# A change to a kernel

A Trainium2 kernel in raw Bass. Each change is traced through the code before it is run; then its result is given, and at the end why.

## The inputs

From the reference program:

~~~python
kernel_name = 'mk_xattn_ffn_d1_seqx_r2_6088c4'
~~~

The reference program's inputs, by name, type and shape:

~~~text
x: float32 [2, 2048, 512]
ctx_1024: float32 [2, 128, 512]
mask_Bx1xSxS2_fk0: float32 [2, 1, 2048, 128]
L0_xattn_wq_w: float32 [512, 512]
L0_xattn_wq_b: float32 [512]
L0_xattn_wk_w: float32 [512, 512]
L0_xattn_wk_b: float32 [512]
L0_xattn_wv_w: float32 [512, 512]
L0_xattn_wv_b: float32 [512]
L0_xattn_wo_w: float32 [512, 512]
L0_xattn_wo_b: float32 [512]
L0_ffn_w_freq_real: float32 [512, 512]
L0_ffn_w_freq_imag: float32 [512, 512]
L0_ffn_bias: float32 [512]
~~~

## The kernel

This version passes the check below. Parts that the changes do not touch are left out, as marked.

~~~python
from contextlib import ExitStack
import concourse.bass as bass
from concourse import mybir
ALU = mybir.AluOpType
ACT = mybir.ActivationFunctionType
AX = mybir.AxisListType
F32 = mybir.dt.float32
F32R = mybir.dt.float32r
F16 = mybir.dt.float16
D = 512
NB = 2
S = 2048
KEYS = 128
# ... lines 14 to 20 stand in the diff
NX = 7
NM = 4
NT = 2
NZ = 3
NO = 8
SQ = 8.0
# ... lines 27 to 45 stand in the diff
            0: [("WO", c - 2, 0)],
            1: [("WO", c - 2, 1)],
            2: [("FF", c - 3, 0)],
# ... lines 49 to 55 stand in the diff
        lates = list(range(base + len(mid), len(fills)))
        items = []
        if 0 <= v - 2 < NS:
            items += [("PT", v - 2, 0), ("PT", v - 2, 1)]
        items += [("G", n) for n in mids]
        if 0 <= v + 1 < NS:
            items += [("S", v + 1, 0), ("S", v + 1, 1)]
        if 0 <= v - 3 < NS:
            items += [("PV", v - 3)]
# ... lines 65 to 83 stand in the diff
            return stack.enter_context(nc.semaphore(name))
        base = 16512
        top = nc.sbuf_usable_end
        stack.enter_context(nc.sbuf_tensor("arena", [128, (top - base) // 4 - 16], F32))
        pos = [base]
        def sb(name, shape, dt, where=None):
            n = 2 if dt == F16 else 4
            for s in shape[1:]:
                n *= s
            n = (n + 31) // 32 * 32
            a = pos[0] if where is None else where
            if where is None:
                pos[0] += n
            assert a + n <= top, (name, a + n, top)
            return nc.alloc_sbuf_tensor_at(name, shape, dt, offset=a), a
        xs, _ = sb("xs", [128, NX, 2, D], F32)
        xtr, _ = sb("xtr", [128, NT, 4, CH], F32)
        xth, _ = sb("xth", [128, 2, 4, CH], F16)
        xtl, _ = sb("xtl", [128, 2, 4, CH], F16)
        srow, _ = sb("srow", [128, 2, CH], F16)
        wz, _ = sb("wz", [128, D], F16)
        stok, _ = sb("stok", [128, 2, 2, 128], F32)
        wqh, _ = sb("wqh", [128, 4, D], F16)
        wql, _ = sb("wql", [128, 4, D], F16)
        woh, _ = sb("woh", [128, 4, D], F16)
# ... lines 109 to 115 stand in the diff
        vs, _ = sb("vs", [128, NB, D], F32)
        ident, _ = sb("ident", [128, 128], F32)
        ms, _ = sb("ms", [128, NM, 2, KEYS], F32)
        zs, _ = sb("zs", [128, NZ, 2, 4, KEYS], F32)
        pt, a_pt = sb("pt", [128, 2, 4, CH], F32)
        rec, a_rec = sb("rec", [128, 2, CH], F32)
        rzb, _ = sb("rzb", [128, 2, 8, 32], F32)
        cn, a_cn = sb("cn", [128, 2, CH], F32)
        ch, a_ch = sb("ch", [128, 2, 4, CH], F16)
        cl, a_cl = sb("cl", [128, 2, 4, CH], F16)
        x1, a_x1 = sb("x1", [128, NO, D], F32)
        x1nh, _ = sb("x1nh", [128, 2, D], F16)
        x1nl, _ = sb("x1nl", [128, 2, D], F16)
        x1h, _ = sb("x1h", [128, 2, 4, 128], F16)
        x1l, _ = sb("x1l", [128, 2, 4, 128], F16)
        mh, _ = sb("mh", [128, 4, D], F16)
        ml, _ = sb("ml", [128, 4, D], F16)
        assert pos[0] == a_x1 + 32768
        tb, _ = sb("tb", [128, 4, D], F32)
        bob, _ = sb("bob", [128, D], F32)
        bfb, _ = sb("bfb", [128, D], F32)
        selh, _ = sb("selh", [128, 128], F16)
        selb, _ = sb("selb", [128, 128], F32)
        bkc, _ = sb("bkc", [128, 4], F32)
        half, _ = sb("half", [128, 2, 2], F32)
        st1, _ = sb("st1", [128, 2, 6], F32)
        ag1, _ = sb("ag1", [128, 2, 2, 2], F32)
        ve1, _ = sb("ve1", [128, 2], F32)
        rs1, _ = sb("rs1", [128, 4, 2], F32)
        h16, _ = sb("h16", [128, 2, 2], F16)
        st2, _ = sb("st2", [128, 2, 6], F32)
        ag2, _ = sb("ag2", [128, 2, 2], F32)
        ve2, _ = sb("ve2", [128, 2], F32)
        rs2, _ = sb("rs2", [128, NO], F32)
        stu, _ = sb("stu", [128, 6], F32)
        agu, _ = sb("agu", [128, 2], F32)
        nmin, _ = sb("nmin", [128, 4, 8], F32)
        nbias, _ = sb("nbias", [128, 4, 8], F32)
        zsum, _ = sb("zsum", [128, 4, 8], F32)
        rz, _ = sb("rz", [128, 4, 8], F32)
        us, a_us = sb("us", [128, 4, D], F32)
# ... lines 157 to 163 stand in the diff
        kl, _ = sb("kl", [128, 4, NB, KEYS], F16)
        lp, _ = sb("lp", [128, 16, 512], F32, a_x1)
        wqs, _ = sb("wqs", [128, 4, D], F32, a_us)
        wos, _ = sb("wos", [128, 4, D], F32, a_wv)
        bank = [stack.enter_context(nc.psum_tensor(f"bank{i}", [128, 512], F32)) for i in range(8)]
        A, PB, CX, G = bank[0:2], bank[2:4], bank[4], bank[5:8]
        d_x = [sem(f"d_x{i}") for i in range(NX)]
        d_m = [sem(f"d_m{i}") for i in range(NM)]
        d_q = [sem(f"d_q{i}") for i in range(2)]
        d_o = [sem(f"d_o{i}") for i in range(NO)]
# ... lines 174 to 180 stand in the diff
        g_done, sc_done, pt_done, pv_done = (sem(n) for n in ("g_done", "sc_done", "pt_done", "pv_done"))
        g_hi, ex_done, pt_copied, ch_done = (sem(n) for n in ("g_hi", "ex_done", "pt_copied", "ch_done"))
        w_hi, rc_done = sem("w_hi"), sem("rc_done")
        h1_done, h2_done, st_done, wz_hi = (sem(n) for n in ("h1_done", "h2_done", "st_done", "wz_hi"))
        g_free, tt_done, eq_done, mn_done = (sem(n) for n in ("g_free", "tt_done", "eq_done", "mn_done"))
        rz_done, cn_done, s1_done, a1_done, s2_done, a2_done, w_lo = (
            sem(n) for n in ("rz_done", "cn_done", "s1_done", "a1_done", "s2_done", "a2_done", "w_lo"))
        u_done, wz_lo, l0_done = sem("u_done"), sem("wz_lo"), sem("l0_done")
        p_l1, p_l2, p_zero = (sem(n) for n in ("p_l1", "p_l2", "p_zero"))
        p_const, p_ms, p_nb, p_cl, p_st, p_xb, p_r2, p_x1b, p_sm, p_l, p_rz = (
            sem(n) for n in ("p_const", "p_ms", "p_nb", "p_cl", "p_st", "p_xb", "p_r2", "p_x1b", "p_sm", "p_l", "p_rz"))
        hi_count = {}
        for n, f in enumerate(fills):
            if f[0] in ("Q", "M", "K", "W1"):
                hi_count[n] = len(hi_count) + 1
# ... lines 196 to 200 left out
        def w_view(w):
            return w.rearrange("(k p) n -> p k n", p=128)
        def stack_head(eng, c, j):
# ... lines 204 to 219 stand in the diff
            def load_x(c):
                if c >= NX:
                    sp.wait_ge(g_free, at["WO", c - NX, 1] + 1)
                sp.dma_start(xs[:, c % NX], x_d[:, c]).then_inc(d_x[c % NX], 16)
            def load_xt(c):
                if c == NT:
                    sp.wait_ge(l0_done, 1)
                elif c > NT:
                    sp.wait_ge(p_l1, c - NT)
                sp.dma_start(xtr[:, c % NT], xt[:, c]).then_inc(d_xt[c % NT], 16)
            def load_mask(c):
                if c >= NM:
                    sp.wait_ge(tt_done, 2 * (4 * (c - NM) + 3) + 2)
                sp.dma_start(ms[:, c % NM], m_d[:, c]).then_inc(d_m[c % NM], 16)
            def stack_q(c):
# ... lines 235 to 241 stand in the diff
                sp.wait_ge(p_l2, n + 1)
                if c >= 1:
                    sp.wait_ge(g_done, at["FF", c - 1, t] + 1)
                for src, dst in ((x1nh, x1h), (x1nl, x1l)):
                    sp.dma_start_transpose(dst[:, t], src[:, t]).then_inc(d_t2[t], 16)
            def store(c, t):
                n = tile_of(c, t)
                sp.wait_ge(g_free, at["FF", c, t] + 1)
# ... lines 250 to 314 stand in the diff
        def _(pe):
            def split_mm(o, pairs):
                mm = []
                for (h, l), (m, n) in pairs:
                    mm += [(h, m), (h, n), (l, m)]
                for i, (a, b) in enumerate(mm):
                    last = pe.matmul(o, a, b, start=(i == 0), stop=(i == len(mm) - 1))
                return last
            def full_mm(o, pairs):
                for i, (a, b) in enumerate(pairs):
                    last = pe.matmul(o, a, b, start=(i == 0), stop=(i == len(pairs) - 1))
                return last
# ... lines 327 to 331 left out
            def fill(n):
                kind, c, *rest = fills[n]
                f = rest[0] if rest else 0
                o = G[n % 3]
                if n >= 3:
                    pe.wait_ge(g_free, n - 2)
                if kind == "CT":
                    if c == 0:
                        pe.wait_ge(d_eye, 16)
                        pe.wait_ge(d_cx, 16)
                    for k in range(4):
# ... lines 343 to 352 stand in the diff
                    last = full_mm(o[:], [(selh[:], w[:, k, :]) for w in (wqh, wql) for k in range(4)] + [(selb[:], bqb[:])])
                elif kind == "ST":
# ... lines 355 to 361 stand in the diff
                    u, dt = divmod(c, 2)
                    pairs = []
                    for part in range(2):
                        for k in range(2):
                            lhs = lp[:, 4 * (2 * u + part), 256 * k + 128 * dt:256 * k + 128 * dt + 128]
                            pairs.append((lhs, tb[:, 2 * part + k, :]))
                    last = full_mm(o[:], pairs)
                elif kind == "M":
                    pe.wait_ge(g_free, at["U", 3] + 1)
# ... lines 371 to 388 stand in the diff
                    pe.wait_ge(w_lo, 4)
                    pe.wait_ge(ch_done, 4 * c + 4)
                    pe.wait_ge(p_cl, 4 * c + 4)
                    g = slice(128 * f, 128 * f + 128)
                    last = split_mm(o[:], [((ch[:, c % 2, k, g], cl[:, c % 2, k, g]), (woh[:, k, :], wol[:, k, :]))
                                           for k in range(4)])
                elif kind == "FF":
                    pe.wait_ge(g_free, at["M", 3] + 1)
                    pe.wait_ge(d_t2[f], 32 * (c + 1))
                    last = split_mm(o[:], [((x1h[:, f, k, :], x1l[:, f, k, :]), (mh[:, k, :], ml[:, k, :]))
                                           for k in range(4)])
                last.then_inc(g_done, 1)
# ... lines 401 to 412 stand in the diff
                last.then_inc(sc_done, 1)
            def turn(s, f):
                n = 2 * s + f
                pe.wait_ge(ex_done, s + 1)
                if n >= 2:
                    pe.wait_ge(pt_copied, n - 1)
                for i in range(2):
                    for t in range(2):
                        a = 256 * i + 128 * t
                        last = pe.transpose(PB[f][:, a:a + 128], zs[:, s % NZ, t, 2 * f + i, :], ident[:])
                last.then_inc(pt_done, 1)
            def weigh(s):
                c, g = divmod(s, 4)
                b = c // (NC // NB)
                pe.wait_ge(pt_copied, 2 * s + 2)
                if s >= 1:
                    pe.wait_ge(cn_done, s)
                else:
                    pe.wait_ge(g_free, at["V", 0] + 1)
                pe.wait_ge(p_rz, s + 1)
                for t in range(2):
                    pe.transpose(CX[:, 256 + 128 * t:384 + 128 * t],
                                 rzb[:, s % 2, 4 * t:4 * t + 4, :], ident[:])
                for j in range(4):
                    h = 32 * (4 * g + j)
# ... lines 438 to 453 stand in the diff
                if c == 0:
                    act.wait_ge(p_zero, 2)
                return act.copy(srow[0:64, c % 2], src[0:64, 256:512])
            def hi(n):
                kind, c, *rest = fills[n]
                if kind == "ST":
                    act.wait_ge(g_done, n + 1)
                    stat_copy(G[n % 3], c).then_inc(st_done, 1)
                if n not in hi_count:
                    return
                f = rest[0] if rest else 0
                src = G[n % 3]
                act.wait_ge(g_done, n + 1)
                if kind == "M":
                    last = act.activation(mh[:, c, :], src[:], ACT.Identity, scale=SO)
# ... lines 469 to 484 stand in the diff
                act.wait_ge(d_xt[c % NT], 16 * (c // NT + 1))
                if c >= 2:
                    act.wait_ge(g_done, at["Q", c - 2, 3] + 1)
                act.copy(xth[:, c % 2], xtr[:, c % NT]).then_inc(h1_done, 1)
            def norm_hi2(c, t):
                n = tile_of(c, t)
                act.wait_ge(g_free, at["WO", c, t] + 1)
# ... lines 492 to 494 left out
            def exps(s, t):
                if t == 0:
                    act.wait_ge(p_nb, s + 1)
                for j in range(4):
                    z = zs[:, s % NZ, t, j, :]
                    i = 4 * t + j
                    last = act.activation(z, z, ACT.Exp, bias=nbias[:, s % 4, i:i + 1], scale=-NEG,
                                          accum_out=zsum[:, s % 4, i:i + 1])
                if t == 1:
                    last.then_inc(ex_done, 1)
# ... lines 505 to 512 left out
            def ctx_hi(s):
                c, g = divmod(s, 4)
                act.wait_ge(cn_done, s + 1)
# ... lines 516 to 530 stand in the diff
                    copy_rec(v - 4)
                if 0 <= v - 1 < NS:
                    exps(v - 1, 0)
                if 0 <= v - 2 < NS:
                    copy_pt(v - 2, 0)
                    copy_pt(v - 2, 1)
                if 0 <= v - 1 < NS:
                    exps(v - 1, 1)
                if 0 <= v - 4 < NS:
                    ctx_hi(v - 4)
                for n in held + mids:
                    hi(n)
                if r == 1 and 0 <= c - 2 < NC:
# ... lines 544 to 558 stand in the diff
                kind, c, *rest = fills[n]
                f = rest[0] if rest else 0
                src = G[n % 3]
                if n in hi_count:
                    dve.wait_ge(g_hi, hi_count[n])
                elif kind == "ST":
                    dve.wait_ge(st_done, c + 1)
# ... lines 566 to 572 stand in the diff
                elif kind == "U":
                    dve.bn_stats(stu[:], src[:]).then_inc(u_done, 1)
# ... lines 575 to 577 left out
                    last = dve.tensor_scalar(us[:, c, :], src[:], agu[:, 0:1], 1.0 / D, ALU.subtract, ALU.mult)
                elif kind == "M":
# ... lines 580 to 589 stand in the diff
                    dve.wait_ge(wz_lo, 1)
                    dve.engine_nop().then_inc(g_free, 1)
                    return
                elif kind == "ST":
                    dve.engine_nop().then_inc(g_free, 1)
                    return
                elif kind == "Q":
                    last = dve.tensor_tensor(ql[:, c % 2, f, :], src[:, 0:256], qh[:, c % 2, f, :], ALU.subtract)
                elif kind == "WO":
# ... lines 599 to 609 left out
                last.then_inc(g_free, 1)
            def mask_mul(s, t):
                n = 2 * s + t
                c = s // 4
                dve.wait_ge(sc_done, n + 1)
                dve.wait_ge(p_ms, c + 1)
                if t == 0 and s >= NZ:
                    dve.wait_ge(pt_done, 2 * (s - NZ) + 2)
                dve.tensor_tensor(zs[:, s % NZ, t], A[n % 2][:].rearrange("p (h k) -> p h k", h=4),
                                  ms[:, c % NM, t, :].unsqueeze(1).broadcast_to([128, 4, KEYS]),
                                  ALU.mult).then_inc(tt_done, 1)
            def zero_to_neg(s):
                z = zs[:, s % NZ].rearrange("p t h k -> p (t h k)")
                dve.wait_ge(tt_done, 2 * s + 2)
                dve.scalar_tensor_tensor(out=z, in0=z, scalar=0.0, in1=z, op0=ALU.is_equal,
                                         op1=ALU.subtract).then_inc(eq_done, 1)
            def least(s):
                dve.wait_ge(eq_done, s + 1)
                dve.tensor_reduce(nmin[:, s % 4, :], zs[:, s % NZ].rearrange("p t h k -> p (t h) k"),
                                  AX.X, ALU.min).then_inc(mn_done, 1)
# ... lines 630 to 632 left out
            def ctx_norm(s):
# ... lines 634 to 636 left out
                dve.tensor_tensor(cn[:, s % 2, :], CX[:, 0:256], rec[:, s % 2, :], ALU.mult).then_inc(cn_done, 1)
            def split_lo0():
                dve.wait_ge(h1_done, 1)
                dve.tensor_tensor(xtl[:, 0], xtr[:, 0], xth[:, 0], ALU.subtract).then_inc(l0_done, 1)
            def stats1(c, t):
# ... lines 642 to 648 left out
                dve.bn_stats(st1[:, t, :], xs[:, c % NX, t, :]).then_inc(s1_done, 1)
            def mean1(c, t):
# ... lines 651 to 656 stand in the diff
                if n >= 2:
                    dve.wait_ge(p_r2, n - 1)
                dve.bn_stats(st2[:, t, :], x1[:, n % NO, :]).then_inc(s2_done, 1)
            def mean2(c, t):
# ... lines 661 to 680 stand in the diff
                if 0 <= v < NS:
                    zero_to_neg(v)
                if 0 <= v - 4 < NS:
                    ctx_norm(v - 4)
                if 0 <= v < NS:
                    least(v)
# ... lines 687 to 693 stand in the diff
                    tasks.append((stats2, mean2, c - 2, 1))
                for stats, _, *ct in tasks:
                    stats(*ct)
                if 0 <= v - 2 < NS:
                    recip(v - 2)
                for _, mean, *ct in tasks:
                    mean(*ct)
                if v in (6, 7):
                    k = slice(2 * (v - 6), 2 * (v - 6) + 2)
                    dve.wait_ge(w_hi, 3)
                    dve.scalar_tensor_tensor(out=wol[:, k], in0=wos[:, k], scalar=SO, in1=woh[:, k],
                                             op0=ALU.mult, op1=ALU.subtract).then_inc(w_lo, 1)
        @block.gpsimd
        def _(pool):
# ... lines 708 to 712 left out
            def stat_cols(c):
                pool.wait_ge(a1_done, 2 * c + 2)
                a = ag1[:, c % 2]
                step(pool.tensor_scalar(ve1[:], a[:, :, 1], EPS, None, ALU.add))
                if c >= 4:
                    pool.wait_ge(p_ms, c - 3)
                pool.tensor_tensor(rs1[:, c % 4], ve1[:], half[:, 0], ALU.pow)
                step(pool.tensor_tensor(a[:, :, 1], ve1[:], half[:, 1], ALU.pow))
                step(pool.tensor_copy(h16[:], a))
                if c >= 2:
                    pool.wait_ge(st_done, c - 1)
                z = stok[:, c % 2, :, 0:64].rearrange("p t (u w) -> p t u w", u=2)[:, :, :, 0:2]
                step(pool.tensor_copy(z, h16[:].unsqueeze(2).broadcast_to([128, 2, 2, 2])))
                pool.tensor_tensor(stok[:, c % 2, :, 2:4], a, h16[:], ALU.subtract).then_inc(p_st, 1)
            def split_lo(c):
                pool.wait_ge(h1_done, c + 1)
                pool.tensor_tensor(xtl[:, c % 2], xtr[:, c % NT], xth[:, c % 2], ALU.subtract).then_inc(p_l1, 1)
            def add_bo(c, t):
                if c == 0 and t == 0:
                    pool.wait_ge(d_bb, 2 * 16)
                pool.wait_ge(a1_done, 2 * c + t + 1)
                z = xs[:, c % NX, t, :]
                pool.tensor_tensor(z, z, bob[:], ALU.add).then_inc(p_xb, 1)
            def rstd2(c, t):
# ... lines 737 to 739 left out
                if n >= NO:
                    pool.wait_ge(g_free, at["FF", (n - NO) // 2, t] + 1)
                pool.tensor_tensor(rs2[:, n % NO:n % NO + 1], ve2[:, t:t + 1], half[:, 0, 0:1], ALU.pow).then_inc(p_r2, 1)
            def norm_lo2(c, t):
                n = tile_of(c, t)
                pool.wait_ge(h2_done, n + 1)
                pool.tensor_tensor(x1nl[:, t], x1[:, n % NO, :], x1nh[:, t], ALU.subtract).then_inc(p_l2, 1)
            def add_bf(c, t):
# ... lines 748 to 752 left out
                pool.tensor_tensor(z, z, bfb[:], ALU.add).then_inc(p_x1b, 1)
            def scale_mask(c):
                pool.wait_ge(d_m[c % NM], 16 * (c // NM + 1))
                pool.wait_ge(p_st, c + 1)
                for t in range(2):
                    z = ms[:, c % NM, t]
                    last = pool.tensor_scalar(z, z, rs1[:, c % 4, t:t + 1], MASK_SCALE, ALU.mult, ALU.mult)
                last.then_inc(p_ms, 1)
            def bias(s):
                pool.wait_ge(mn_done, s + 1)
                if s >= 4:
                    pool.wait_ge(ex_done, s - 3)
                pool.tensor_scalar(nbias[:, s % 4, :], nmin[:, s % 4, :], NEG, None, ALU.mult).then_inc(p_nb, 1)
            def spread(s):
# ... lines 767 to 769 left out
                pool.tensor_copy(rzb[:, s % 2], rz[:, s % 4, :].unsqueeze(2).broadcast_to([128, 8, 32])).then_inc(p_rz, 1)
            def ctx_lo(s):
                c, g = divmod(s, 4)
                pool.wait_ge(ch_done, s + 1)
                pool.tensor_tensor(cl[:, c % 2, g, :], cn[:, s % 2, :], ch[:, c % 2, g, :],
                                   ALU.subtract).then_inc(p_cl, 1)
            def fold(q):
                o1, o2 = ((ALU.add, ALU.add), (ALU.subtract, ALU.add),
                          (ALU.add, ALU.subtract), (ALU.subtract, ALU.subtract))[q]
                pool.wait_ge(d_lp[q], 16)
                for i, (a, b, o) in enumerate(((0, 1, o1), (2, 3, o1), (0, 2, o2))):
                    if i == 2:
                        pool.wait_ge(p_l, 3 * q + 2)
                    a, b = 4 * q + a, 4 * q + b
                    pool.tensor_tensor(lp[:, a, :], lp[:, a, :], lp[:, b, :], o).then_inc(p_l, 1)
            pool.memset(half[:, 0], -0.5).then_inc(p_const, 1)
# ... lines 786 to 801 stand in the diff
                    add_bf(c - 3, 0)
                    add_bf(c - 3, 1)
                if r == 1 and 0 <= c - 2 < NC:
                    rstd2(c - 2, 0)
                if r == 2 and 0 <= c - 2 < NC:
                    rstd2(c - 2, 1)
# ... lines 808 to 829 stand in the diff
    n = D // 2
    k = np.arange(n)
    p, q = k, (D - k) % D
# ... lines 833 to 847 left out
    parts = np.stack([m.reshape(2, 128, n).transpose(1, 0, 2).reshape(128, 2 * n) for m in l1 + l2 + l3 + l4], 1)
    return np.ascontiguousarray(parts)
def select_rows():
    import numpy as np
    sums, pick = np.zeros((128, 128), np.float16), np.zeros((128, 128), np.float32)
    sums[:, [0, 2, 32]] = -1.0
    pick[0, [1, 3, 33]] = SQ
# ... lines 855 to 864 left out
def kernel(x, ctx_1024, mask_Bx1xSxS2_fk0, L0_xattn_wq_w, L0_xattn_wq_b, L0_xattn_wk_w, L0_xattn_wk_b,
# ... lines 866 to 881 left out
    args = [nc.dram_tensor(n, a.shape, mybir.dt.from_np(a.dtype), kind="ExternalInput").ap()
            for n, a in arrays.items()]
    args.append(nc.dram_tensor("out_0", (NB, S, D), F32, kind="ExternalOutput").ap())
# ... lines 885 to 887 left out
~~~

## The check

Each version is built for the chip and then run in the instruction-level simulator with its race detector on. The run must end, and the outputs must be finite and agree with the reference within bounds. A version can fail by a data race, a semaphore race, a deadlock, NaN or inf, wrong values, a read of memory that it has not written, or a refusal by the build. The simulator fills memory that was never written with NaN and refuses most reads of bytes that still belong to an earlier tile.

## Change 1, to the kernel above

~~~diff
--- before.py
+++ after.py
@@ -14,7 +14,7 @@
 CH = 256
 NC = NB * S // CH
 NS = 4 * NC
-V0, V1 = -11, NS + 16
+V0, V1 = 2, NS + 16
 NEG = 1e9
 MASK_SCALE = 1e-9 / 32.0 ** 0.5 / 8.0
 EPS = 1e-5
@@ -27,19 +27,22 @@
 SO = 16.0
 def plan():
     fills, slots, held = [], {}, []
+    lead = [("CT", 0), ("CT", 1), ("K", 0), ("K", 1), ("ST", 0), ("W1", 0), ("Q", 0, 0), ("Q", 0, 1), ("S", 0),
+            ("Q", 0, 2), ("Q", 0, 3), ("S", 1), ("ST", 1), ("Q", 1, 0), ("Q", 1, 1), ("Q", 1, 2), ("S", 2),
+            ("Q", 1, 3)]
+    front = []
+    for f in lead:
+        if f[0] == "S":
+            front += [("S", f[1], 0), ("S", f[1], 1)]
+        else:
+            front.append(("G", len(fills)))
+            fills.append(f)
     early = {
-        -10: [("CT", 0)],
-        -9: [("K", 0)],
-        -8: [("W1", 0), ("ST", 0)],
-        -7: [("Q", 0, 0), ("Q", 0, 1)],
-        -6: [("Q", 0, 2), ("Q", 0, 3)],
-        -5: [("ST", 1), ("V", 0)],
-        -4: [("Q", 1, 0), ("Q", 1, 1)],
-        0: [("Q", 1, 2), ("Q", 1, 3), ("ST", 2)],
-        1: [("CT", 1), ("K", 1)], 2: [("V", 1)],
-        3: [("U", 0)], 4: [("U", 1)], 5: [("U", 2)], 6: [("U", 3)],
-        7: [("M", 0)], 9: [("M", 1)], 10: [("M", 2)], 11: [("M", 3)],
+        2: [("V", 0), ("ST", 2)], 3: [("V", 1)],
+        4: [("U", 0)], 5: [("U", 1)], 6: [("U", 2)], 7: [("U", 3)],
+        8: [("M", 0)], 9: [("M", 1)], 10: [("M", 2)], 11: [("M", 3)],
     }
+    queries = {2: [(2, 0), (2, 1)], 3: [(2, 2)], 4: [(2, 3), (3, 0)], 5: [(3, 1), (3, 2)]}
     for v in range(V0, V1):
         c, r = divmod(v, 4)
         mid = {
@@ -49,7 +52,7 @@
             3: [("FF", c - 3, 1)],
         }[r]
         mid = [f for f in mid if 0 <= f[1] < NC] + early.get(v, [])
-        late = [f for f in [("Q", c + 2, r)] if 2 <= f[1] < NC]
+        late = [("Q",) + f for f in queries.get(v, [divmod(v + 9, 4)]) if f[0] < NC]
         base = len(fills)
         fills += mid + late
         mids = list(range(base, base + len(mid)))
@@ -65,19 +68,19 @@
         items += [("G", n) for n in lates]
         slots[v] = (items, held, mids)
         held = lates
-    return fills, slots
+    return fills, front, slots
 def stats_slot(c, t):
-    return (-10, -7, -4)[c] if c < 3 else 4 * (c - 4) + 2 + t
+    return 4 * (c - 4) + 2 + t
 def small_slot(c):
-    return (-9, -6, -3)[c] if c < 3 else 4 * (c - 3)
+    return 2 if c == 3 else 4 * (c - 3)
 def hi_slot(c):
-    return (-10, -6, -3)[c] if c < 3 else 4 * (c - 3)
+    return 2 if c == 3 else 5 if c == 4 else 4 * (c - 3)
 def lo_slot(c):
-    return (-8, -5, -2)[c] if c < 3 else 4 * (c - 3) + 3
-def bo_slot(c, t):
-    return c + 1 if c < 3 else 4 * (c - 3) + 2 if t == 0 else 4 * (c - 2)
+    return 3 if c == 3 else 4 * (c - 3) + 2
+def bo_slot(c):
+    return c + 5 if c < 5 else 4 * (c - 3) + 3
 def build(nc, x, xt, ctx_in, mask, wq, bq, wk, bk, wv, bv, wo, bo, lparts, tables, bf, eye, sums, pick, out):
-    fills, slots = plan()
+    fills, front, slots = plan()
     at = {f: n for n, f in enumerate(fills)}
     with ExitStack() as stack:
         def sem(name):
@@ -109,7 +112,7 @@
         wol, _ = sb("wol", [128, 4, D], F16)
         qh, _ = sb("qh", [128, 2, 4, CH], F16)
         ql, _ = sb("ql", [128, 2, 4, CH], F16)
-        qs0, _ = sb("qs0", [128, 4, 4, CH], F16)
+        qs0, a_qs = sb("qs0", [128, 4, 4, CH], F16)
         qs1, _ = sb("qs1", [128, 4, 4, CH], F16)
         qs = [qs0, qs1]
         ks, _ = sb("ks", [128, 4, 4, NB, KEYS], F16)
@@ -157,7 +160,9 @@
         wvs, a_wv = sb("wvs", [128, 4, D], F32)
         wks, _ = sb("wks", [128, 4, D], F32, a_pt)
         cxs, _ = sb("cxs", [128, NB, D], F32, a_ch)
-        cxt, _ = sb("cxt", [128, NB, 4, KEYS], F32, a_cl)
+        cxt, _ = sb("cxt", [128, 4, NB, KEYS], F32, a_cl)
+        kbd, _ = sb("kbd", [128, 2, 4, 4, KEYS], F16, a_qs)
+        kbz, _ = sb("kbz", [128, 2048], F32, a_qs)
         bvb, _ = sb("bvb", [128, D], F32, a_cn)
         bqb, _ = sb("bqb", [128, D], F32, a_rec)
         kh, _ = sb("kh", [128, 4, NB, KEYS], F16)
@@ -174,7 +179,7 @@
         d_eye, d_cx, d_wk, d_wv, d_wo, d_bb = (sem(f"d_{n}") for n in ("eye", "cx", "wk", "wv", "wo", "bb"))
         d_wq = [sem(f"d_wq{i}") for i in range(2)]
         d_b, d_bv, d_tb, d_sel = (sem(f"d_{n}") for n in ("b", "bv", "tb", "sel"))
-        d_ks = [sem(f"d_ks{i}") for i in range(NB)]
+        d_ks, kb_done, p_kz = sem("d_ks"), sem("kb_done"), sem("p_kz")
         d_xt = [sem(f"d_xt{i}") for i in range(NT)]
         d_lp = [sem(f"d_lp{i}") for i in range(4)]
         d_t2 = [sem(f"d_t2{i}") for i in range(2)]
@@ -204,16 +209,18 @@
             for k, src in enumerate((qh, ql, qh)):
                 eng.dma_start(qs[c % 2][32 * k:32 * k + 32, :, j, :],
                               src[32 * j:32 * j + 32, c % 2, :, :]).then_inc(d_q[c % 2], 16)
-        def stack_k(eng, b, parts):
-            for k in parts:
+        def stack_k(eng):
+            for k in range(3):
                 if k == 2:
-                    eng.wait_ge(g_free, at["K", b] + 1)
+                    eng.wait_ge(g_free, at["K", 1] + 1)
                 else:
-                    eng.wait_ge(g_hi, hi_count[at["K", b]])
+                    eng.wait_ge(g_hi, hi_count[at["K", 1]])
                 src = kl if k == 2 else kh
                 for j in range(4):
-                    eng.dma_start(ks[32 * k:32 * k + 32, :, j, b, :],
-                                  src[32 * j:32 * j + 32, :, b, :]).then_inc(d_ks[b], 16)
+                    eng.dma_start(ks[32 * k:32 * k + 32, :, j, :, :],
+                                  src[32 * j:32 * j + 32, :, :, :]).then_inc(d_ks, 16)
+        def row(v):
+            return v.rearrange("(o n) -> o n", o=1).broadcast_to([128, D])
         block = stack.enter_context(nc.Block())
         @block.sync
         def _(sp):
@@ -235,7 +242,7 @@
                 sp.wait_ge(g_free, at["Q", c, 3] + 1)
                 if c >= 2:
                     sp.wait_ge(sc_done, 2 * (4 * (c - 2) + 3) + 2)
-                for j in range(2 if c == 0 else 4):
+                for j in range(4):
                     stack_head(sp, c, j)
             def turn_x1n(c, t):
                 n = tile_of(c, t)
@@ -250,65 +257,58 @@
                 sp.dma_start(o_d[:, n], x1[:, n % NO, :]).then_inc(d_o[n % NO], 16)
             def load_parts(i):
                 sp.dma_start(lp[:, 4 * i:4 * i + 4, :], lparts[:, 4 * i:4 * i + 4, :]).then_inc(d_lp[i], 16)
-            def row(v):
-                return v.rearrange("(o n) -> o n", o=1).broadcast_to([128, D])
             sp.dma_start(cxs[:], ctx_in.rearrange("b k d -> k b d")).then_inc(d_cx, 16)
             sp.dma_start(ident[:], eye).then_inc(d_eye, 16)
+            load_x(0)
             sp.dma_start(wks[:], w_view(wk)).then_inc(d_wk, 16)
             for i in range(2):
                 sp.dma_start(wqs[:, 2 * i:2 * i + 2], w_view(wq)[:, 2 * i:2 * i + 2]).then_inc(d_wq[i], 16)
             load_xt(0)
-            load_x(0)
-            sp.dma_start(bkc[:], bk).then_inc(d_b, 16)
-            sp.dma_start(selh[:], sums).then_inc(d_sel, 16)
-            sp.dma_start(selb[:], pick).then_inc(d_sel, 16)
-            sp.dma_start(bqb[:], row(bq)).then_inc(d_sel, 16)
+            load_mask(0)
+            load_x(1)
             load_xt(1)
-            load_x(1)
+            load_x(2)
             sp.dma_start(wvs[:], w_view(wv)).then_inc(d_wv, 16)
             sp.dma_start(bvb[:], row(bv)).then_inc(d_bv, 16)
-            load_mask(0)
-            load_x(2)
+            load_mask(1)
+            load_parts(0)
+            stack_k(sp)
+            load_xt(2)
             load_x(3)
-            load_parts(0)
-            stack_k(sp, 0, (1, 2))
+            load_parts(1)
+            load_parts(2)
+            load_parts(3)
             sp.dma_start(tb[:], tables).then_inc(d_tb, 16)
-            load_mask(1)
+            load_xt(3)
+            sp.dma_start(bob[:], row(bo)).then_inc(d_bb, 16)
+            sp.dma_start(bfb[:], row(bf)).then_inc(d_bb, 16)
+            load_x(4)
+            load_mask(2)
+            stack_q(1)
+            load_xt(4)
             for v in range(V0, V1):
                 c, r = divmod(v, 4)
-                if v == -5:
-                    load_xt(2)
-                    stack_q(0)
-                    load_xt(3)
-                    load_parts(1)
-                    sp.dma_start(bob[:], row(bo)).then_inc(d_bb, 16)
-                    sp.dma_start(bfb[:], row(bf)).then_inc(d_bb, 16)
-                    load_x(4)
-                    load_parts(2)
-                    load_parts(3)
-                if v == 1:
-                    stack_q(1)
-                if v == 2:
-                    stack_k(sp, 1, (0, 1, 2))
                 if v == 3:
                     sp.wait_ge(g_done, at["V", 1] + 1)
                     sp.dma_start(wos[:], w_view(wo)).then_inc(d_wo, 16)
+                if v == 5:
+                    stack_q(2)
                 if r == 0 and 0 <= c - 3 < NC:
                     turn_x1n(c - 3, 1)
-                if r == 0 and 2 <= c + 2 < NC:
+                if r == 0 and 3 <= c + 2 < NC:
                     load_mask(c + 2)
                 if r == 0 and 0 <= c - 4 < NC:
                     store(c - 4, 1)
-                if r == 0 and 4 <= c + 4 < NC:
+                if r == 0 and 5 <= c + 4 < NC:
                     load_xt(c + 4)
-                if r == 1 and 2 <= c + 1 < NC:
-                    stack_q(c + 1)
                 if r == 3 and 0 <= c - 2 < NC:
                     turn_x1n(c - 2, 0)
                 if r == 3 and 5 <= c + 5 < NC:
                     load_x(c + 5)
                 if r == 3 and 0 <= c - 3 < NC:
                     store(c - 3, 0)
+                if r == 3 and 3 <= c + 2 < NC:
+                    stack_q(c + 2)
             for i in range(NO):
                 sp.wait_ge(d_o[i], 16 * len(range(i, 2 * NC, NO)))
         @block.tensor
@@ -343,10 +343,11 @@
                         last = pe.transpose(o[:, 128 * k:128 * k + 128], cxs[:, c, 128 * k:128 * k + 128], ident[:])
                 elif kind == "K":
                     pe.wait_ge(d_wk, 16)
-                    pe.wait_ge(g_free, at["CT", c] + 1)
-                    for g in range(4):
-                        last = full_mm(o[:, 128 * g:128 * g + 128],
-                                       [(wks[:, k, 128 * g:128 * g + 128], cxt[:, c, k, :]) for k in range(4)])
+                    pe.wait_ge(g_free, at["CT", 1] + 1)
+                    for i in range(2):
+                        g = 128 * (2 * c + i)
+                        last = full_mm(o[:, 256 * i:256 * i + 256],
+                                       [(wks[:, k, g:g + 128], cxt[:, k]) for k in range(4)])
                 elif kind == "W1":
                     pe.wait_ge(d_sel, 3 * 16)
                     pe.wait_ge(w_lo, 2)
@@ -355,7 +356,7 @@
                     last = stat_rows(o, c)
                 elif kind == "V":
                     pe.wait_ge(d_wv, 16)
-                    last = full_mm(o[:], [(cxt[:, c, k, :], wvs[:, k, :]) for k in range(4)])
+                    last = full_mm(o[:], [(cxt[:, k, c, :], wvs[:, k, :]) for k in range(4)])
                 elif kind == "U":
                     pe.wait_ge(p_l, 6 if c < 2 else 12)
                     pe.wait_ge(d_tb, 16)
@@ -371,18 +372,20 @@
                     last = full_mm(o[:], [(us[:, k, 128 * c:128 * c + 128], tb[:, k, :]) for k in range(4)])
                 elif kind == "Q":
                     pe.wait_ge(w_lo, 2)
-                    pe.wait_ge(wz_lo, 1)
                     if c == 0:
                         pe.wait_ge(l0_done, 1)
                     else:
                         pe.wait_ge(p_l1, c)
-                    pe.wait_ge(st_done, c + 1)
                     g = slice(128 * f, 128 * f + 128)
                     mm = []
                     for k in range(4):
                         mm += [(wqh[:, k, g], xth[:, c % 2, k]), (wql[:, k, g], xth[:, c % 2, k]),
                                (wqh[:, k, g], xtl[:, c % 2, k])]
-                    last = full_mm(o[:, 0:256], mm + [(wz[:, g], srow[:, c % 2])])
+                    for i, (a, b) in enumerate(mm):
+                        pe.matmul(o[:, 0:256], a, b, start=(i == 0), stop=False)
+                    pe.wait_ge(wz_lo, 1)
+                    pe.wait_ge(st_done, c + 1)
+                    last = pe.matmul(o[:, 0:256], wz[:, g], srow[:, c % 2], start=False, stop=True)
                     if f == 2 and 3 <= c + 1 < NC:
                         last = stat_rows(o, c + 1)
                 elif kind == "WO":
@@ -401,12 +404,22 @@
             def scores(s, t):
                 n = 2 * s + t
                 c, g = divmod(s, 4)
-                if g == 0 and c % (NC // NB) == 0:
-                    pe.wait_ge(d_ks[c // (NC // NB)], 12 * 16)
-                if g == 0:
-                    pe.wait_ge(d_q[c % 2], 12 * 16 * (c // 2 + 1))
                 if n >= 2:
                     pe.wait_ge(tt_done, n - 1)
+                if c == 0:
+                    pe.wait_ge(kb_done, 8)
+                    pe.wait_ge(g_free, at["Q", 0, g] + 1)
+                    tok = slice(128 * t, 128 * t + 128)
+                    for j in range(4):
+                        last = full_mm(A[n % 2][:, 128 * j:128 * j + 128],
+                                       [(qh[:, 0, g, tok], kbd[:, 0, g, j, :]), (ql[:, 0, g, tok], kbd[:, 0, g, j, :]),
+                                        (qh[:, 0, g, tok], kbd[:, 1, g, j, :])])
+                    last.then_inc(sc_done, 1)
+                    return
+                if s == 4:
+                    pe.wait_ge(d_ks, 12 * 16)
+                if g == 0:
+                    pe.wait_ge(d_q[c % 2], 12 * 16 * ((c + 1) // 2))
                 for j in range(4):
                     last = pe.matmul(A[n % 2][:, 128 * j:128 * j + 128], qs[c % 2][0:96, g, j, 128 * t:128 * t + 128],
                                      ks[0:96, g, j, c // (NC // NB), :], start=True, stop=True)
@@ -438,16 +451,15 @@
                     last = pe.matmul(CX[32 * j:32 * j + 32, 0:256], vs[:, b, h:h + 32],
                                      pt[:, s % 2, j, :], start=True, stop=True)
                 last.then_inc(pv_done, 1)
-            for v in range(V0, V1):
-                for item in slots[v][0]:
-                    if item[0] == "S":
-                        scores(*item[1:])
-                    elif item[0] == "G":
-                        fill(item[1])
-                    elif item[0] == "PT":
-                        turn(*item[1:])
-                    else:
-                        weigh(item[1])
+            for item in front + [i for v in range(V0, V1) for i in slots[v][0]]:
+                if item[0] == "S":
+                    scores(*item[1:])
+                elif item[0] == "G":
+                    fill(item[1])
+                elif item[0] == "PT":
+                    turn(*item[1:])
+                else:
+                    weigh(item[1])
         @block.scalar
         def _(act):
             def stat_copy(src, c):
@@ -469,16 +481,19 @@
                 elif kind == "K":
                     if c == 0:
                         act.wait_ge(d_b, 16)
-                    for g in range(4):
-                        last = act.activation(kh[:, g, c], src[:, 128 * g:128 * g + 128], ACT.Identity,
-                                              bias=bkc[:, g:g + 1])
+                    for i in range(2):
+                        g = 2 * c + i
+                        last = act.activation(kh[:, g].rearrange("p b k -> p (b k)"), src[:, 256 * i:256 * i + 256],
+                                              ACT.Identity, bias=bkc[:, g:g + 1])
                 elif kind == "W1":
                     last = act.copy(wz[:], src[:])
                 elif kind == "Q":
                     if f == 2 and 3 <= c + 1 < NC:
                         stat_copy(src, c + 1).then_inc(st_done, 1)
-                    if f == 0 and c >= 2:
-                        act.wait_ge(d_q[c % 2], 12 * 16 * (c // 2))
+                    if f == 0 and c == 2:
+                        act.wait_ge(sc_done, 8)
+                    if f == 0 and c >= 3:
+                        act.wait_ge(d_q[c % 2], 12 * 16 * ((c - 1) // 2))
                     last = act.copy(qh[:, c % 2, f, :], src[:, 0:256])
                 last.then_inc(g_hi, 1)
             def split_hi(c):
@@ -516,15 +531,34 @@
                 if g == 0 and c >= 2:
                     act.wait_ge(g_done, at["WO", c - 2, 1] + 1)
                 act.copy(ch[:, c % 2, g, :], cn[:, s % 2, :]).then_inc(ch_done, 1)
+            act.dma_start(bkc[:], bk).then_inc(d_b, 16)
+            act.dma_start(selh[:], sums).then_inc(d_sel, 16)
+            act.dma_start(selb[:], pick).then_inc(d_sel, 16)
+            act.dma_start(bqb[:], row(bq)).then_inc(d_sel, 16)
+            for i in range(2):
+                k = slice(2 * i, 2 * i + 2)
+                act.wait_ge(d_wq[i], 16)
+                act.activation(wqh[:, k], wqs[:, k], ACT.Identity, scale=SQ).then_inc(w_hi, 1)
+            hi(at["K", 0])
+            hi(at["K", 1])
+            split_hi(0)
+            hi(at["ST", 0])
+            hi(at["W1", 0])
+            split_hi(1)
+            for f in range(4):
+                hi(at["Q", 0, f])
+            exps(0, 0)
+            hi(at["ST", 1])
+            hi(at["Q", 1, 0])
+            exps(0, 1)
+            hi(at["Q", 1, 1])
+            split_hi(2)
+            hi(at["Q", 1, 2])
+            hi(at["Q", 1, 3])
             for v in range(V0, V1):
                 c, r = divmod(v, 4)
                 held, mids = slots[v][1:]
-                if v == -10:
-                    for i in range(2):
-                        k = slice(2 * i, 2 * i + 2)
-                        act.wait_ge(d_wq[i], 16)
-                        act.activation(wqh[:, k], wqs[:, k], ACT.Identity, scale=SQ).then_inc(w_hi, 1)
-                if v == 4:
+                if v == 5:
                     act.wait_ge(d_wo, 16)
                     act.activation(woh[:], wos[:], ACT.Identity, scale=SO).then_inc(w_hi, 1)
                 if 0 <= v - 4 < NS:
@@ -544,15 +578,9 @@
                     norm_hi2(c - 2, 0)
                 if r == 2 and 0 <= c - 2 < NC:
                     norm_hi2(c - 2, 1)
-                for a in range(NC):
+                for a in range(3, NC):
                     if hi_slot(a) == v:
                         split_hi(a)
-                if v == -9:
-                    stack_k(act, 0, (0,))
-                if v == -6:
-                    act.wait_ge(g_free, at["Q", 0, 3] + 1)
-                    for j in range(2, 4):
-                        stack_head(act, 0, j)
         @block.vector
         def _(dve):
             def lo(n):
@@ -566,7 +594,7 @@
                 else:
                     dve.wait_ge(g_done, n + 1)
                 if kind == "CT":
-                    last = dve.tensor_copy(cxt[:, c], src[:].rearrange("p (k n) -> p k n", k=4))
+                    last = dve.tensor_copy(cxt[:, :, c], src[:].rearrange("p (k n) -> p k n", k=4))
                 elif kind == "V":
                     dve.wait_ge(d_bv, 16)
                     last = dve.tensor_tensor(vs[:, c, :], src[:], bvb[:], ALU.add)
@@ -580,10 +608,12 @@
                     last = dve.scalar_tensor_tensor(out=ml[:, c, :], in0=src[:], scalar=SO, in1=mh[:, c, :],
                                                     op0=ALU.mult, op1=ALU.subtract)
                 elif kind == "K":
-                    for g in range(4):
+                    for i in range(2):
+                        g = 2 * c + i
                         last = dve.scalar_tensor_tensor(
-                            out=kl[:, g, c], in0=src[:, 128 * g:128 * g + 128], scalar=bkc[:, g:g + 1],
-                            in1=kh[:, g, c], op0=ALU.add, op1=ALU.subtract)
+                            out=kl[:, g].rearrange("p b k -> p (b k)"), in0=src[:, 256 * i:256 * i + 256],
+                            scalar=bkc[:, g:g + 1], in1=kh[:, g].rearrange("p b k -> p (b k)"),
+                            op0=ALU.add, op1=ALU.subtract)
                 elif kind == "W1":
                     last = dve.tensor_tensor(wz[32:64], src[32:64], wz[32:64], ALU.subtract)
                     last.then_inc(wz_lo, 1)
@@ -651,6 +681,17 @@
                 n = tile_of(c, t)
                 dve.wait_ge(s1_done, n + 1)
                 dve.bn_aggr(ag1[:, c % 2, t, :], st1[:, t, :]).then_inc(a1_done, 1)
+            def moments(c):
+                for stats in (stats1, mean1):
+                    for t in range(2):
+                        stats(c, t)
+            def spread_k():
+                dve.wait_ge(p_kz, 1)
+                dve.wait_ge(g_free, at["K", 1] + 1)
+                for i, src in enumerate((kh, kl)):
+                    for j in range(4):
+                        q = slice(32 * j, 32 * j + 32)
+                        dve.tensor_copy(kbd[q, i, :, j, :], src[q, :, 0, :]).then_inc(kb_done, 1)
             def stats2(c, t):
                 n = tile_of(c, t)
                 dve.wait_ge(g_free, at["WO", c, t] + 1)
@@ -661,20 +702,41 @@
                 n = tile_of(c, t)
                 dve.wait_ge(s2_done, n + 1)
                 dve.bn_aggr(ag2[:, t, :], st2[:, t, :]).then_inc(a2_done, 1)
+            lo(at["CT", 0])
+            lo(at["CT", 1])
+            moments(0)
+            for i in range(2):
+                k = slice(2 * i, 2 * i + 2)
+                dve.wait_ge(w_hi, i + 1)
+                dve.scalar_tensor_tensor(out=wql[:, k], in0=wqs[:, k], scalar=SQ, in1=wqh[:, k],
+                                         op0=ALU.mult, op1=ALU.subtract).then_inc(w_lo, 1)
+            lo(at["K", 0])
+            lo(at["K", 1])
+            split_lo0()
+            lo(at["ST", 0])
+            spread_k()
+            lo(at["W1", 0])
+            moments(1)
+            lo(at["Q", 0, 0])
+            lo(at["Q", 0, 1])
+            mask_mul(0, 0)
+            mask_mul(0, 1)
+            zero_to_neg(0)
+            least(0)
+            lo(at["Q", 0, 2])
+            lo(at["Q", 0, 3])
+            moments(2)
+            mask_mul(1, 0)
+            mask_mul(1, 1)
+            zero_to_neg(1)
+            lo(at["ST", 1])
+            least(1)
+            for f in range(4):
+                lo(at["Q", 1, f])
+            moments(3)
             for v in range(V0, V1):
                 c, r = divmod(v, 4)
                 held, mids = slots[v][1:]
-                if v == -9:
-                    for stats in (stats1, mean1):
-                        for t in range(2):
-                            stats(0, t)
-                    split_lo0()
-                if v == -10:
-                    for i in range(2):
-                        k = slice(2 * i, 2 * i + 2)
-                        dve.wait_ge(w_hi, i + 1)
-                        dve.scalar_tensor_tensor(out=wql[:, k], in0=wqs[:, k], scalar=SQ, in1=wqh[:, k],
-                                                 op0=ALU.mult, op1=ALU.subtract).then_inc(w_lo, 1)
                 if 0 <= v < NS:
                     mask_mul(v, 0)
                     mask_mul(v, 1)
@@ -687,7 +749,7 @@
                 for n in held + mids:
                     lo(n)
                 tasks = []
-                tasks += [(stats1, mean1, a, t) for a in range(1, NC) for t in range(2) if stats_slot(a, t) == v]
+                tasks += [(stats1, mean1, a, t) for a in range(4, NC) for t in range(2) if stats_slot(a, t) == v]
                 if r == 0 and 0 <= c - 2 < NC:
                     tasks.append((stats2, mean2, c - 2, 0))
                 if r == 1 and 0 <= c - 2 < NC:
@@ -786,16 +848,24 @@
             pool.memset(half[:, 1], 0.5).then_inc(p_const, 1)
             pool.memset(stok[:], 0.0).then_inc(p_zero, 1)
             pool.memset(srow[:], 0.0).then_inc(p_zero, 1)
+            pool.memset(kbz[:], 0.0).then_inc(p_kz, 1)
             pool.wait_ge(p_const, 2)
             pool.wait_ge(p_zero, 2)
+            stat_cols(0)
+            scale_mask(0)
+            stat_cols(1)
+            split_lo(1)
+            bias(0)
+            stat_cols(2)
+            split_lo(2)
+            bias(1)
+            scale_mask(1)
+            fold(0)
             for v in range(V0, V1):
                 c, r = divmod(v, 4)
                 if 0 <= v - 3 < NS:
                     spread(v - 3)
-                for a in range(1, 3):
-                    if lo_slot(a) == v:
-                        split_lo(a)
-                for a in range(NC):
+                for a in range(3, NC):
                     if small_slot(a) == v:
                         stat_cols(a)
                 if r == 1 and 0 <= c - 3 < NC:
@@ -808,22 +878,20 @@
                     norm_lo2(c - 2, 0)
                 if r == 3 and 0 <= c - 2 < NC:
                     norm_lo2(c - 2, 1)
-                if v == -4:
-                    scale_mask(0)
                 if 0 <= v < NS:
                     bias(v)
                 if 0 <= v - 4 < NS:
                     ctx_lo(v - 4)
                 for a in range(NC):
-                    for t in range(2):
-                        if bo_slot(a, t) == v:
-                            add_bo(a, t)
-                if r == 0 and 1 <= c + 1 < NC:
+                    if bo_slot(a) == v:
+                        add_bo(a, 0)
+                        add_bo(a, 1)
+                if r == 0 and 2 <= c + 1 < NC:
                     scale_mask(c + 1)
                 for a in range(3, NC):
                     if lo_slot(a) == v:
                         split_lo(a)
-                for q in {-1: [0], 0: [1], 1: [2], 2: [3]}.get(v, []):
+                for q in {2: [1], 3: [2], 4: [3]}.get(v, []):
                     fold(q)
 def host_layout(wr, wi):
     import numpy as np
~~~

### Trace

1. Hunks in order.
 - `V0` goes from -11 to 2. `plan` gains `lead`/`front`, a new `early` and `queries`.
 - Slot functions change (`stats_slot`, `small_slot`, `hi_slot`, `lo_slot`, `bo_slot`).
 - `cxt` becomes [128,4,NB,KEYS]. `kbd` (F16) and `kbz` (F32) are placed at `a_qs`, over `qs0`.
 - Semaphores: one `d_ks`, new `kb_done` and `p_kz`.
 - `stack_k` handles both batches at once; `row` moves outward.
 - SP prologue and loop are reordered. Four constant loads move to the scalar queue.
 - PE: K covers both batches per half of g, Q waits late for `wz_lo` and `st_done`, and scores of chunk 0 use `kbd`.
 - ACT, DVE and Pool get straight-line prologues.

2. Fill numbers: CT0=0, CT1=1, K0=2, K1=3, ST0=4, W1=5, Q00..Q01=6,7, Q02,Q03=8,9, ST1=10, Q10..Q13=11..14. Slot 2: V0=15, ST2=16, late Q20=17, Q21=18. Slot 3: V1=19, Q22=20. Slot 4: U0=21, Q23=22, Q30=23. Slot 5: U1=24, Q31, Q32=25,26. Slot 6: U2=27 and divmod(15,4)=(3,3). Slot 7 begins (4,0). Every Q appears once. DVE's prologue `lo` order is 0..14, then held+mids 15,16 / 17,18,19 / 20,21, so `g_free` counts match indices. ACT's order of K0,K1,W1,Q00.. matches `hi_count`.

3. Sizes of the aliases: `kbd` holds 2·4·4·128 F16 = 8192 B, `kbz` 2048·4 = 8192 B, `qs0` 4·4·256·2 = 8192 B. `cxt` stays 4096 B. No growth.

4. Who writes `kbd` before PE reads it? Pool does `memset(kbz[:], 0.0).then_inc(p_kz, 1)`. DVE waits `p_kz` 1 and `g_free` at K1+1, then makes 8 copies into partitions 32j..32j+31, each incrementing `kb_done`. PE waits `kb_done` 8. The zeros in the other partitions reach PE through DVE's wait. Float32 zero bits are F16 zeros. Operands start in the same quadrant.

5. Is the block form right? For head j only partitions 32j.. of `kbd[:, i, g, j, :]` are nonzero, so contracting all 128 channels of `qh[:, 0, g, tok]` leaves that head. The terms are qh·kh + ql·kh + qh·kl, the same as the stacked rows (qh,ql,qh) against (kh,kh,kl). The source takes batch 0, which is chunk 0's. Each j group starts after the previous one finished in the bank. The Trainium skill's PSUM page says first_mm clears bits, not data, so earlier columns stay.

6. When is `kbd` overwritten? `stack_q(0)` is gone; the first writer of `qs0` is `stack_q(2)` at SP slot 5, which waits `sc_done` 2·3+2=8, all eight chunk-0 score groups. `qh[:,0]` is overwritten by Q20: ACT waits `sc_done` 8, and DVE's `ql` follows through `g_hi`. Could that wait deadlock? S3 stands in PE slot 2 before fill 17, needing `tt_done` 5 and 6 from `mask_mul(2)` at the head of DVE slot 2. It cannot.

7. `d_q` counts. c=1: 192·(2//2)=192 after `stack_q(1)`. c=2: 192·(3//2)=192 on `d_q[0]`. c=3: 384 on `d_q[1]`. c=4: 384 on `d_q[0]`. ACT: c=3 waits 192·1 on `d_q[1]`, c=4 waits 192 on `d_q[0]`, c=5 waits 384. `stack_q(3)` needs `sc_done` 16, after S4's wait passed, and `stack_q(4)` needs Q43, after Q40's wait. No second batch can meet an earlier wait.

8. K: `cxt[:, k]` is [128,2,128], 256 moving columns into a 256-column half bank. The element counts agree and dim 0 is the partition. K0 yields g=0,1 and K1 g=2,3, matching `g = 2 * c + i`. The open point is whether the builder accepts a 3-D moving operand with a flat output; neither the code nor the Trainium skill gives a rule against it, and an access pattern with several free dims is an ordinary one. PE waits CT1, so both halves of `cxt` exist. `stack_k` is 12 DMAs, and S4 waits 12·16.

9. Prologue liveness.
 - PE ST0 needs `p_st` 1: Pool `stat_cols(0)` needs `a1_done` 2 from `moments(0)`.
 - Q00 needs `l0_done`, `wz_lo`, `st_done` 1, all earlier in their engines' lists.
 - S0 leads to `mask_mul(0)`, then `least(0)`. Pool reaches `bias(0)` after `stat_cols(1)` (`a1_done` 4, `moments(1)` already done) and `split_lo(1)` (`h1_done` 2, ACT already past).
 - ACT `exps(0,0)` then gets `p_nb` 1, and `hi(ST1)` follows.
 - PE Q12=13 waits `g_free` 11, DVE's `lo(ST1)`, which needs `st_done` 2 and S1, both before it.
 - S2 needs `tt_done` 3 and 4. Q13 needs `g_free` 12.
 - PE turn(0) needs `ex_done` 1 from `exps(0,1)`, in ACT's prologue.
 No cycle.

10. SP: `stack_k` waits K1, `load_xt(2)` waits `l0_done`, `load_xt(3)` `p_l1` 1, `stack_q(1)` Q13, `load_xt(4)` `p_l1` 2. ACT's `split_hi(2)` needs `load_xt(2)`, which does not depend on it. DVE's `moments(3)` needs `load_x(3)`, behind only `stack_k`'s K1 waits and `l0_done`. Fine.

11. Skipped slots 0 and 1: `mask_mul`, `least`, `bias` for 0 and 1, exps(0), scores 0..2 are all in prologues. exps(1) and `recip(0)` fall in slot 2. `scale_mask` 0,1 prologue, 2 at slot 4; masks 0..2 prologue, 3 at slot 4; xt 0..4, then 5 at slot 4; x 0..4, then 5 at slot 3.

12. Steady slots for chunk c: xt load 4c-16, hi 4c-12, lo 4c-10, first Q 4c-9. hi waits Q(c-2,3) at 4c-14. c=4: hi slot 5, Q23 slot 4. Stats rows for c ride Q(c-1,2) at 4c-11, `stat_cols` at 4c-12; c=3: Q22 slot 3, `stat_cols` slot 2. `stat_cols(4)` needs `a1_done` 10 from DVE slots 2,3. `add_bo(0)` at 5 precedes WO(0,0) at 8, and order by c is 5,6,7,8,9,11,15,19. The waits inside `stats1` and WO's `lo` are left out.

13. Other aliases. V1 now runs in slot 3 and reads `cxt` and `bvb`, while chunk 0 writes `cn` and `cl` in slot 4. DVE does `lo(V1)` after its `g_done`, then `ctx_norm(0)`. `ch` and `cl` follow through `cn_done` and `ch_done`. The Trainium skill gives the Vector queue as strict FIFO. DVE also waits on its own later count (`tt_done`) between them, closing the write-after-read. `wos` waits `g_done` V1. `lp` against x1: U3 is slot 7, WO(0,0) slot 8 on the in-order PE, and DVE writes after `g_done`. `mh` comes after M waits U3. `us` is written at slot 4, after DVE's own reads and `w_hi`.

14. Folds: q=0 prologue, 1,2,3 in slots 2,3,4. U0 needs `p_l` 6, U2 in slot 6 needs 12. `woh` at ACT slot 5, `wol` at DVE 6,7, WO at 8 waits `w_lo` 4. Met.

15. PE slot 4: U0 needs `g_free` 19 and Q30 needs `g_free` 21 (Q22's `lo`, DVE slot 4), `p_l1` 3 (Pool slot 3) and `st_done` 4 (ACT slot 4). No reverse dependence.

16. Weighing: no fault found. The riskiest new access is `kbd` over `qs0`, closed by `kb_done` 8 before the reads and `sc_done` 8 in `stack_q(2)`. The remaining doubt is the 3-D moving operand of K and the waits left out. The forecast is a pass.

Verdict before the run: it passes the check (chance of passing: 85 in 100).

### Result

The version read memory that it had not written, or went out of bounds.

~~~text
RuntimeError: Attempt to read data for sbuf tensor kbd_109 (id: 67) accessed memory that's potentially conflicting with
  - kbz_110 (line 101, 
~~~

## Trying a fix

The message names a read of `kbd` that touches bytes attributed to `kbz`; the text is cut after "line 101", so the rest of that line is unknown. `kbd` and `kbz` share `a_qs` and 8192 B. Pool zeroes those bytes through `kbz`. `spread_k` then writes, for each j, only partitions 32j to 32j+31 through `kbd`. `scores` of chunk 0 reads all 128 partitions of `kbd[:, 0, g, j, :]`, so three quarters of that operand was written only through `kbz`. Waiting for `p_kz` and `kb_done` orders the accesses but does not make those zeros belong to `kbd`. The change's new `kbz` line and memset set this off. The repair here writes the zeros through `kbd` itself; narrowing the matmuls would give up the block form. `kbz` has no other use and is removed.

~~~diff
--- before.py
+++ after.py
@@ -163,5 +163,4 @@
         cxt, _ = sb("cxt", [128, 4, NB, KEYS], F32, a_cl)
         kbd, _ = sb("kbd", [128, 2, 4, 4, KEYS], F16, a_qs)
-        kbz, _ = sb("kbz", [128, 2048], F32, a_qs)
         bvb, _ = sb("bvb", [128, D], F32, a_cn)
         bqb, _ = sb("bqb", [128, D], F32, a_rec)
@@ -849,5 +848,5 @@
             pool.memset(stok[:], 0.0).then_inc(p_zero, 1)
             pool.memset(srow[:], 0.0).then_inc(p_zero, 1)
-            pool.memset(kbz[:], 0.0).then_inc(p_kz, 1)
+            pool.memset(kbd[:].rearrange("p i g j k -> p (i g j k)"), 0.0).then_inc(p_kz, 1)
             pool.wait_ge(p_const, 2)
             pool.wait_ge(p_zero, 2)
~~~

The memset now covers the same 8192 B as 4096 F16 elements of `kbd`, so every byte that `scores` reads was written through that tensor. The one `p_kz` increment still precedes the eight copies, and no count or space total grows. `qs0` is refilled by `stack_q(2)` on rows 0 to 95, and only those are read. The remaining risk is a later fault that the early stop hid, in the reordered slots or the left-out waits. Chance of passing: 84 in 100.

The patched version passed the check.

The run confirms that zeroing under `kbd`'s own name removes the refusal and that nothing behind it fails the check; the patched version was not run on a chip. The same bytes get the same zero bits under the same waits, so the patch quiets the check while the program computes as before. It gives up no part of the change, though the memset now counts 4096 elements in place of 2048.

## Why change 1 failed

The rule comes from the check's text: the simulator refuses most reads of bytes that still belong to an earlier tile. Ordering is no remedy for that, and it was present. Before the change these lines were safe because chunk 0 read `qs0` on partitions 0 to 95 only, all filled through `qs` by `stack_head`. A chip would likely be unharmed: the bits are equal and the waits order memset, copies and matmuls.

The trace in hindsight. Step 4 went wrong. It settled values and order, with "Float32 zero bits are F16 zeros" and the chain of waits, but assumed that a write under one name serves a read under another. Setting the 32 partitions per head of `kbd[q, i, :, j, :]` against the full read of `kbd[:, 0, g, j, :]` would have shown, for each head, 96 partitions never written as `kbd`. Step 3 had even listed the two names as aliases of 8192 bytes.

Step 16 then named `kbd` over `qs0` as the riskiest access and passed over the nearer alias. Its doubt about the 3-D moving operand of K is settled by the patched version, which keeps that operand and passes. The order in steps 4 and 6 and the wait counts in step 7 hold.

To carry over. When a change lays two named tensors over the same bytes and writes them through one to read through the other, check that every byte read was last written under the reader's own name; equal bit patterns and a complete chain of waits do not satisfy this checker.
